# A change to a kernel

A Trainium2 kernel in raw Bass. Each change is traced through the code before it is run; then its result is given, and at the end why.

## The inputs

From the reference program:

~~~python
kernel_name = 'mk_pixart_seq_d1_seqx_r4_915f68'
~~~

The reference program's inputs, by name, type and shape:

~~~text
x: float32 [4, 512, 256]
cond_1024: float32 [4, 256]
ctx_768: float32 [4, 512, 192]
L0_xcond_ln1_w: float32 [256]
L0_xcond_ln1_b: float32 [256]
L0_xcond_g1_w: float32 [256, 256]
L0_xcond_g1_b: float32 [256]
L0_xcond_b1_w: float32 [256, 256]
L0_xcond_b1_b: float32 [256]
L0_xcond_ln2_w: float32 [256]
L0_xcond_ln2_b: float32 [256]
L0_xcond_g2_w: float32 [256, 256]
L0_xcond_g2_b: float32 [256]
L0_xcond_b2_w: float32 [256, 256]
L0_xcond_b2_b: float32 [256]
L0_xcond_sa_wq: float32 [256, 1024]
L0_xcond_sa_wkv: float32 [256, 2048]
L0_xcond_sa_wo: float32 [1024, 256]
L0_xcond_sa_bo: float32 [256]
L0_xcond_ca_lnc_w: float32 [192]
L0_xcond_ca_lnc_b: float32 [192]
L0_xcond_ca_wq: float32 [256, 1024]
L0_xcond_ca_wkv: float32 [192, 2048]
L0_xcond_ca_wo: float32 [1024, 256]
L0_xcond_ca_bo: float32 [256]
L0_xcond_ff_w1: float32 [256, 1024]
L0_xcond_ff_b1: float32 [1024]
L0_xcond_ff_w2: float32 [1024, 256]
L0_xcond_ff_b2: float32 [256]
~~~

## The kernel

This version passes the check below. Parts that the changes do not touch are left out, as marked.

~~~python
import concourse.bass as bass
from concourse import mybir
from contextlib import ExitStack
F32 = mybir.dt.float32
F32R = mybir.dt.float32r
I32 = mybir.dt.int32
ALU = mybir.AluOpType
ACT = mybir.ActivationFunctionType
AX = mybir.AxisListType
NB = 4
N = 512
TT = N // 128
D = 256
KT = D // 128
DC = 192
CK = DC // KT
DH = 64
H = 16
NP = H // 2
FF = 4 * D
FT = FF // 128
EPS = 1e-5
NEWTON = 3
RSQRT_GUESS = float(0x5F3759DF)
QKV = 3 * 128
WQKV = KT * QKV
WPACK = WQKV + D
PAIRS = 2 * NP * NB
QUADS = PAIRS // 2
FIRST = -4
JOBS = 2 * QUADS
SCALE = DH ** -0.5
LOADS = (5, 7)
def build(nc, x_d, ctx_d, pack_d, cond_d, ada_d, cols_d, ctxln_d, rows_d, w1_d, w2_d, rope_d, out_d):
    stack = ExitStack()
    with stack:
        attention_only = ExitStack()
        def sb(name, shape, dt=F32, where=stack):
            return where.enter_context(nc.sbuf_tensor(name, shape, dt))
        def sem(name):
            return stack.enter_context(nc.semaphore(name))
# ... lines 42 to 54 left out
        mean_var = sb("mean_var", [128, TT, 2])
        rstd = sb("rstd", [128, TT])
        var_eps = sb("var_eps", [128, TT])
        newton = sb("newton", [128, TT])
        centre = sb("centre", [128, TT])
        z = sb("z", [128, TT, D])
        def asb(name, shape, dt=F32):
            return sb(name, shape, dt, attention_only)
        ctx_hi = asb("ctx_hi", [128, NB, KT, N], F32R)
# ... lines 64 to 100 left out
        ps = stack.enter_context(nc.psum_tensor("ps", [128, 8, N], F32))
        sum_ps = ps[:, 0, :]
        o_ps = sum_ps
        av_ps = ps[:, 1, :]
        max_ps = ps[:, 2, :]
        job_ps = (ps[:, 3, :], ps[:, 4, :])
        side_ps = (ps[:, 5, :], ps[:, 6, :])
        def ln_ps(n, r):
            return ps[:, (7, 6 if n == LAST else 1)[r], :]
        def score_ps(i):
            return ps[:, 2 * (i % 2):2 * (i % 2) + 2, :]
        def peak_ps(i):
            return ps[:, 4 + 2 * (i % 2):6 + 2 * (i % 2), :]
        ada_in = sem("ada_in")
        ada2_in = sem("ada2_in")
# ... lines 116 to 121 left out
        ada_mm = sem("ada_mm")
        ada_step = sem("ada_step")
        rope_wide = sem("rope_wide")
        rope_turned = sem("rope_turned")
        rope_kept = sem("rope_kept")
        ln_step = sem("ln_step")
        ln_newton = sem("ln_newton")
        ln_rows = sem("ln_rows")
        ln_turned = sem("ln_turned")
        ln_scaled = sem("ln_scaled")
        ln_split = sem("ln_split")
        biased = sem("biased")
        w_loaded = sem("w_loaded")
# ... lines 135 to 152 left out
        av_kept = sem("av_kept")
# ... lines 154 to 174 left out
        X, C = 0, 1
        order = [(X, b, 0) for b in range(NB)]
        order += [(C, b, 0) for b in range(NB)]
        order += [(X, b, 0) for b in range(NB)]
        order += [(X, b, 1) for b in range(NB)]
        LAST = len(order) - 1
        def norm_of(kind, sublayer, b):
            return NB + b if kind == C else (b, 2 * NB + b, 3 * NB + b)[sublayer]
        stats_in = {-3: 1, -1: 2, 1: 3, 5: 4, 7: 5, 9: 6, 11: 7}
        for b in range(NB):
            stats_in[QUADS - 5 + 2 * b] = norm_of(X, 1, b)
            stats_in[2 * QUADS - 5 + 2 * b] = norm_of(X, 2, b)
        del stats_in[2 * QUADS + 1]
        turned_in = {p + 1: n for p, n in stats_in.items()}
        STATS = 2 * TT + 2
        STEPS = 4 * NEWTON + 2
        ADA_STEPS = 4 * KT
        split_in = {8 * w + dp: (w + 1, m) for w in range(NP - 1) for m, dp in enumerate((3, 4, 6, 9))}
        def source(n):
            kind, b, _ = order[n]
            return (x[:, b, :, :], 128) if kind == X else (ctx_in[:, :, :], CK)
        def quad(u):
            w, b = divmod(u, NB)
            return w, b, w // (NP // 2)
        def is_pair(g):
            return 0 <= g < PAIRS
        def is_quad(u):
            return 0 <= u < QUADS
        def is_job(j):
            return 0 <= j < JOBS
        def loads_until(w):
            return 16 * sum(LOADS[i // (NP // 2)] for i in range(w + 1))
        def invert_root(eng, n):
            eng.wait_ge(ln_step, STATS * (n + 1))
            at = STEPS * n
            for k in range(NEWTON):
                if k > 0:
                    eng.wait_ge(ln_newton, at)
                eng.tensor_tensor(newton[:, :], rstd[:, :], rstd[:, :], ALU.mult).then_inc(ln_newton, 1)
                eng.wait_ge(ln_newton, at + 1)
                eng.tensor_tensor(newton[:, :], newton[:, :], var_eps[:, :], ALU.mult).then_inc(ln_newton, 1)
                eng.wait_ge(ln_newton, at + 2)
                eng.tensor_scalar(newton[:, :], newton[:, :], -0.5, 1.5, ALU.mult, ALU.add).then_inc(ln_newton, 1)
                eng.wait_ge(ln_newton, at + 3)
                eng.tensor_tensor(rstd[:, :], newton[:, :], rstd[:, :], ALU.mult).then_inc(ln_newton, 1)
                at += 4
            eng.wait_ge(ln_newton, at)
            eng.tensor_tensor(newton[:, :], mean_var[:, :, 0], rstd[:, :], ALU.mult).then_inc(ln_newton, 1)
            eng.wait_ge(ln_newton, at + 1)
            eng.tensor_scalar(centre[:, :], newton[:, :], -1.0, None, ALU.mult).then_inc(ln_newton, 1)
        block = stack.enter_context(nc.Block())
        @block.sync
        def _(sp):
            def load_weights(w):
                raw = w_raw.rearrange("p m (k a c) -> p m k a c", k=KT, a=2)
                for a in range(2):
# ... lines 231 to 247 left out
            def load_ctx(b):
                sp.dma_start(ctx_in[:, :, :], ctx_d[b].rearrange("(t p) d -> p t d", p=128)).then_inc(ctx_loaded, 16)
# ... lines 250 to 269 left out
            for p in range(FIRST, PAIRS):
                if is_job(p + 4):
                    land(p + 4)
                if p % 8 == 1 and p // 8 < NP - 1:
                    w = p // 8
                    sp.wait_ge(w_split, 4 * w + 4)
                    load_weights(w + 1)
                n = turned_in.get(p)
                if n is not None and order[n][0] == C and order[n][1] + 1 < NB:
                    sp.wait_ge(ln_rows, TT * (n + 1))
                    load_ctx(order[n][1] + 1)
                if p == PAIRS - 6:
                    sp.wait_ge(w_split, 4 * NP)
                    sp.dma_start(w1_raw[:, :, :], w1_d).then_inc(ffw_loaded, 16)
# ... lines 284 to 290 left out
        def _(pool):
            pool.memset(ident[:, :], 0.0).then_inc(const_ready, 1)
            pool.memset(zero[:, :], 0.0).then_inc(const_ready, 1)
            pool.memset(pick[:, :].bitcast(F32), 1.0).then_inc(const_ready, 1)
            pool.memset(neg_max[:, :, :, :], 0.0).then_inc(const_ready, 1)
            pool.memset(ones[:, :], 1.0).then_inc(const_ready, 1)
            pool.wait_ge(const_ready, 5)
            pool.affine_select(out=ident[:, :], in_=ident[:, :], compare_op=ALU.not_equal, fill=1.0,
                               base=0, pattern=[[-1, 128]], channel_multiplier=1).then_inc(const_ready, 1)
            def add_probs(g, i):
                if i == 1:
                    pool.wait_ge(exped, 4 * g + 2)
                    if g > 1:
                        pool.wait_ge(summed, g - 1)
                    elif g == 0:
                        pool.wait_ge(rope_wide, 2)
                    pool.tensor_tensor(acc[:, g % 2, :, :], probs[:, 0, :, :], probs[:, 1, :, :], ALU.add)\
                        .then_inc(added, 1)
                else:
                    pool.wait_ge(exped, 4 * g + i + 1)
                    pool.wait_ge(added, 3 * g + i - 1)
                    pool.tensor_tensor(acc[:, g % 2, :, :], acc[:, g % 2, :, :], probs[:, i, :, :], ALU.add).then_inc(added, 1)
            def rotate(j):
                pool.wait_ge(roped, 2 * j + 2)
                if j > 0:
                    pool.wait_ge(landed, 128 * j)
                else:
                    pool.wait_ge(rope_turned, 1)
                pool.tensor_tensor(eo[:, 0, :], tmp[:, 0, 0, :], tmp[:, 1, 1, :], ALU.subtract).then_inc(rotated, 1)
                pool.tensor_tensor(eo[:, 1, :], tmp[:, 0, 1, :], tmp[:, 1, 0, :], ALU.add).then_inc(rotated, 1)
            def add_bias(n):
                b = order[n][1]
                sublayer = sum(1 for kind, _, _ in order[:n] if kind == X) // NB
                pool.wait_ge(ln_rows, TT * (n + 1))
                pool.tensor_tensor(x[:, b, :, :], x[:, b, :, :],
                                   bias_rows[:, sublayer, :].unsqueeze(1).broadcast_to([128, TT, D]),
                                   ALU.add).then_inc(biased, 1)
            def period(p):
                if is_pair(p):
                    add_probs(p, 1)
                    add_probs(p, 2)
                n = stats_in.get(p)
                if n is not None:
                    invert_root(pool, n)
                if is_pair(p):
                    add_probs(p, 3)
                if is_job(p + 4):
                    rotate(p + 4)
                if n is not None and order[n][0] == X:
                    add_bias(n)
            pool.wait_ge(rows_in, 16)
            add_bias(0)
            for p in range(FIRST, PAIRS + 1):
                period(p)
            add_bias(LAST)
        @block.scalar
        def _(act):
            act.preload_act_table_set("natural_log_exp_and_others")
            act.dma_start(cond[:, :, :], cond_d).then_inc(ada_in, 16)
            act.dma_start(ada_w[:, 0:2, :, :], ada_d[:, 0:2]).then_inc(ada_in, 16)
            act.dma_start(cols[:, :], cols_d).then_inc(cols_in, 16)
            act.dma_start(rope_rows[:, 0, :, :], rope_d[:, 0, :, 2, 0:32]).then_inc(rope_in, 16)
            act.dma_start(rope_rows[:, 1, :, :], rope_d[:, 1, :, 2, 32:64]).then_inc(rope_in, 16)
            act.dma_start(ada_w[:, 2:4, :, :], ada_d[:, 2:4]).then_inc(ada2_in, 16)
            act.dma_start(ctx_ln[:, :, :], ctxln_d).then_inc(cols_in, 16)
            act.dma_start(bias_rows[:, :, :], rows_d.partition_broadcast(128)).then_inc(rows_in, 16)
            def norm_rows(n):
                src, rows = source(n)
                act.wait_ge(ln_newton, STEPS * (n + 1))
                if n > 0:
                    act.wait_ge(ln_split, 2 * n)
                for tt in range(TT):
                    act.activation(z[:, tt, 0:KT * rows], src[:, tt, :], ACT.Identity, bias=centre[:, tt:tt + 1],
                                   scale=rstd[:, tt:tt + 1]).then_inc(ln_rows, 1)
            def norm(n, r):
                kind, b, ada = order[n]
                rows = source(n)[1]
                act.wait_ge(ln_turned, 2 * n + 2)
                if kind == X:
                    scale, shift = ada_scale[:, ada, r, b:b + 1], ada_shift[:, ada, r, b:b + 1]
                else:
                    scale, shift = ctx_ln[:, 0, r:r + 1], ctx_ln[:, 1, r:r + 1]
                high = (xn_hi if kind == X else ctx_hi)[0:rows, b, r, :]
                turned_rows = ln_ps(n, r)[0:rows, :]
                act.activation(y[0:rows, r, :], turned_rows, ACT.Identity, bias=shift, scale=scale)
                act.activation(high, turned_rows, ACT.Identity, bias=shift, scale=scale).then_inc(ln_scaled, 1)
            def split_weights(w, m):
                act.wait_ge(w_loaded, loads_until(w))
                if w > 0:
                    last = NB * w - 1
                    if m == 0:
                        act.wait_ge(projected, 4 * last + 2)
                    elif m == 1:
                        act.wait_ge(projected, 4 * last + 4)
                    elif m == 2:
                        act.wait_ge(v_projected, 2 * last + 2)
                    else:
                        act.wait_ge(o_projected, 2 * last + 2)
                if m < 2:
                    for kt in range(KT):
                        c = slice(kt * D, (kt + 1) * D)
                        copied = act.copy(w_hi[:, m, c].rearrange("p (e a f) -> p e a f", e=2, a=4),
                                          w_raw[:, m, c].rearrange("p (a e f) -> p e a f", e=2, a=4))
                    copied.then_inc(w_high, 1)
                else:
                    act.copy(w_hi[:, m, :], w_raw[:, m, :]).then_inc(w_high, 1)
            def exp(g, i):
                act.wait_ge(scored, 4 * g + i + 1)
                if g > 0:
                    act.wait_ge(averaged, 4 * (g - 1) + i + 1)
                    act.wait_ge(added, 3 * (g - 1) + max(i, 1))
                act.activation(probs[:, i, :, :], score_ps(i), ACT.Exp, scale=SCALE).then_inc(exped, 1)
            def guess_inverse(g):
                act.wait_ge(summed, g + 1)
                if g > 0:
                    act.wait_ge(inverted, g)
                act.activation(inv[:, :], sum_ps, ACT.Ln).then_inc(logged, 1)
                act.wait_ge(logged, g + 1)
                act.activation(inv[:, :], inv[:, :], ACT.Exp, scale=-1.0).then_inc(guessed, 1)
            def high_qk(g):
                act.wait_ge(landed, 128 * (2 * (g // 2) + 2))
                if g >= 2:
                    act.wait_ge(scored, 4 * (g - 2) + 4)
                act.copy(hi[:, g % 2, :, :], raw_qk[:, g % 4, :, :]).then_inc(qk_high, 1)
            def keep_av(g):
                act.wait_ge(averaged, 4 * g + 4)
                if g > 0:
                    act.wait_ge(o_ready, g)
                act.copy(av[:, :], av_ps).then_inc(av_kept, 1)
            def keep_max(g):
                act.wait_ge(max_turned, g + 1)
                if g > 0:
                    act.wait_ge(scored, 4 * (g - 1) + 4)
                act.copy(max_rows[:, :], max_ps).then_inc(max_kept, 1)
            def high_o(g):
                act.wait_ge(o_ready, g + 1)
                if g >= 2:
                    act.wait_ge(o_projected, 2 * (g // 2))
                act.copy(o_hi[:, g % 2, :], o_ps).then_inc(o_high, 1)
            def keep_v(u, r):
                act.wait_ge(v_projected, 2 * u + r + 1)
                if u >= 2:
                    act.wait_ge(averaged, 4 * (2 * u - 3) + 4)
                act.copy(v[:, u % 2, 2 * r:2 * r + 2, :],
                         side_ps[r].rearrange("p (t d) -> p t d", t=2)).then_inc(v_kept, 1)
            def split_ffw(m, c):
                cut = slice(c * N, (c + 1) * N)
                if m == 0:
                    act.wait_ge(v_projected, 2 * QUADS)
                    act.wait_ge(ffw_loaded, 16)
                    high, raw = w1_hi.rearrange("p k f -> p (k f)"), w1_raw.rearrange("p k f -> p (k f)")
# ... lines 442 to 445 left out
            def period(p):
                u = p // 2
                if is_pair(p):
                    for i in range(TT):
                        exp(p, i)
                if is_pair(p - 1):
                    guess_inverse(p - 1)
                if is_pair(p + 2):
                    high_qk(p + 2)
                if is_pair(p - 1):
                    high_o(p - 1)
                if is_pair(p):
                    keep_av(p)
                n = turned_in.get(p)
                if n is not None:
                    norm(n, 0)
                    norm(n, 1)
                if is_pair(p + 1):
                    keep_max(p + 1)
                if p in stats_in:
                    norm_rows(stats_in[p])
                if p % 2 == 1 and is_quad(u + 1):
                    keep_v(u + 1, 0)
                    keep_v(u + 1, 1)
                if p in split_in:
                    split_weights(*split_in[p])
                if p in (PAIRS - 2, PAIRS - 1):
                    for c in range(4):
                        split_ffw(p - PAIRS + 2, c)
            split_weights(0, 0)
            act.wait_ge(rope_in, 32)
            for s in range(2):
                act.copy(eo[:, s, :].rearrange("p (t h f) -> p t h f", t=TT, h=4),
                         rope_rows[:, s, :, :].unsqueeze(2).broadcast_to([128, TT, 4, 32])).then_inc(rope_wide, 1)
            act.wait_ge(rope_turned, 1)
            act.copy(rope[:, :, :], ps[:, 1:3, :]).then_inc(rope_kept, 1)
            split_weights(0, 1)
            norm_rows(0)
            act.wait_ge(cols_in, 32)
            act.wait_ge(ada_step, ADA_STEPS)
            norm(0, 0)
            norm(0, 1)
            split_weights(0, 2)
            split_weights(0, 3)
            act.wait_ge(ada_step, 2 * ADA_STEPS)
            for p in range(FIRST, PAIRS + 1):
                period(p)
            def mlp(b):
                for f in range(FT):
                    act.wait_ge(hid_mm, 8 * b + f + 1)
                    if f >= 4:
                        act.wait_ge(hid_split, 8 * b + f - 3)
                    act.activation(hid[:, f % 4, :], ps[:, f % 4, :], ACT.Gelu,
                                   bias=cols[:, 8 * KT + f:8 * KT + f + 1]).then_inc(hid_ready, 1)
            norm_rows(LAST)
            mlp(0)
            norm(LAST, 0)
            norm(LAST, 1)
            for b in range(1, NB):
                mlp(b)
        @block.tensor
        def _(pe):
            def modulate(a):
                pe.wait_ge(*((ada_in, 32), (ada2_in, 16))[a])
                for m in (2 * a, 2 * a + 1):
                    for kt in range(KT):
                        for kc in range(KT):
                            mm = pe.matmul(side_ps[a][:, (m * KT + kt) * NB:(m * KT + kt + 1) * NB],
                                           ada_w[:, m, kc, kt * 128:(kt + 1) * 128], cond[:, kc, :],
                                           start=(kc == 0), stop=(kc == KT - 1))
                mm.then_inc(ada_mm, 1)
            def turn_rope():
                pe.wait_ge(const_ready, 6)
                pe.wait_ge(rope_wide, 2)
                for s in range(2):
                    for tt in range(TT):
                        mm = pe.transpose(ps[:, 1 + s, tt * 128:(tt + 1) * 128],
                                          eo[:, s, tt * 128:(tt + 1) * 128], ident[:, :])
                mm.then_inc(rope_turned, 1)
            def parts(out, a_hi, a_lo, b_hi, b_lo, first=True, last=True):
                pe.matmul(out, a_hi, b_hi, start=first, stop=False)
                pe.matmul(out, a_hi, b_lo, start=False, stop=False)
                return pe.matmul(out, a_lo, b_hi, start=False, stop=last)
            def norm(n, r):
                rows = source(n)[1]
                if r == 0:
                    pe.wait_ge(ln_rows, TT * (n + 1))
                out = ln_ps(n, r)
                for tt in range(TT):
                    mm = pe.transpose(out[0:rows, tt * 128:(tt + 1) * 128],
                                      z[:, tt, r * rows:(r + 1) * rows], ident[:, :])
                mm.then_inc(ln_turned, 1)
            def project(j):
                u, k = divmod(j, 2)
                w, b, phase = quad(u)
                pe.wait_ge(w_split, 4 * w + k + 1)
                pe.wait_ge(ln_split, 2 * norm_of(X, phase, b) + 2)
                if k == 1 and phase == 1:
                    pe.wait_ge(ln_split, 2 * norm_of(C, 0, b) + 2)
                    rows, a_hi, a_lo = CK, ctx_hi, ctx_lo
                else:
                    rows, a_hi, a_lo = 128, xn_hi, xn_lo
                for e in range(2):
                    if 0 < j < 4:
                        pe.wait_ge(roped, 2 * (j - 1) + e + 1)
                    for kt in range(KT):
                        c = slice(kt * 256 + e * 128, kt * 256 + (e + 1) * 128)
                        mm = parts(job_ps[e], w_hi[0:rows, k, c], w_lo[0:rows, k, c],
                                   a_hi[0:rows, b, kt, :], a_lo[0:rows, b, kt, :], kt == 0, kt == KT - 1)
                    mm.then_inc(projected, 1)
            def project_v(u, r):
                w, b, phase = quad(u)
                if r == 0:
                    pe.wait_ge(w_split, 4 * w + 3)
                    if u == 0:
                        pe.wait_ge(ada_step, 2 * ADA_STEPS)
                rows, a_hi, a_lo = (CK, ctx_hi, ctx_lo) if phase == 1 else (128, xn_hi, xn_lo)
                for t in range(2):
                    cut = slice((2 * r + t) * 128, (2 * r + t + 1) * 128)
                    for kt in range(KT):
                        c = slice(kt * 256, (kt + 1) * 256)
                        mm = parts(side_ps[r][:, t * D:(t + 1) * D], a_hi[0:rows, b, kt, cut], a_lo[0:rows, b, kt, cut],
                                   w_hi[0:rows, 2, c], w_lo[0:rows, 2, c], kt == 0, kt == KT - 1)
                mm.then_inc(v_projected, 1)
            def project_out(u, r):
                w = quad(u)[0]
                if r == 0:
                    pe.wait_ge(o_low, 2 * u + 2)
                    pe.wait_ge(w_split, 4 * w + 4)
                if u == QUADS - 1:
                    pe.wait_ge(o_added, 2 * (u - 1) + r + 1)
                for t in range(2):
                    cut = slice((2 * r + t) * 128, (2 * r + t + 1) * 128)
                    for a in range(2):
                        c = slice(a * D, (a + 1) * D)
                        mm = parts(side_ps[r][:, t * D:(t + 1) * D], o_hi[:, a, cut], o_lo[:, a, cut],
                                   w_hi[:, 3, c], w_lo[:, 3, c], a == 0, a == 1)
                mm.then_inc(o_projected, 1)
            def side_free(p, r):
                u = p // 2
                if p % 2 == 0 and is_quad(u - 1):
                    pe.wait_ge(o_added, 2 * (u - 1) + r + 1)
                if p % 2 == 1 and is_quad(u + 1):
                    pe.wait_ge(v_kept, 2 * (u + 1) + r + 1)
            def score(g, kt):
                if kt == 0:
                    pe.wait_ge(qk_low, g + 1)
                    pe.wait_ge(max_kept, g + 1)
                    if g > 0:
                        pe.wait_ge(av_kept, g)
                    if g > 1:
                        pe.wait_ge(o_low, g - 1)
                    if g - 1 in turned_in:
                        pe.wait_ge(ln_scaled, 2 * turned_in[g - 1] + 2)
                if kt >= 2:
                    pe.wait_ge(exped, 4 * g + kt - 1)
                cut = slice(kt * 128, (kt + 1) * 128)
                out = score_ps(kt)
                half = (slice(0, DH), slice(DH, 128))
                q_hi, k_hi = hi[:, g % 2, 0, :], hi[:, g % 2, 1, :]
                q_lo, k_lo = lo[:, g % 4, 0, :], lo[:, g % 4, 1, :]
                for h in range(2):
                    pe.matmul(out[:, h, :], pick[half[h], :], max_rows[half[h], :], start=True, stop=False)
                for h in range(2):
                    pe.matmul(out[:, h, :], k_hi[half[h], cut], q_hi[half[h], :], start=False, stop=False)
                for h in range(2):
                    pe.matmul(out[:, h, :], k_hi[half[h], cut], q_lo[half[h], :], start=False, stop=False)
                for h in range(2):
                    mm = pe.matmul(out[:, h, :], k_lo[half[h], cut], q_hi[half[h], :], start=False, stop=True)
                mm.then_inc(scored, 1)
            def peak(g, i):
                p = g - 1
                if i == 0:
                    pe.wait_ge(qk_high, g + 1)
                    if is_job(p + 3):
                        pe.wait_ge(roped, 2 * (p + 3) + 2)
                if i < 2:
                    side_free(p - 1, i)
                    if i == 1 and p - 1 in turned_in:
                        pe.wait_ge(ln_scaled, 2 * turned_in[p - 1] + 1)
                else:
                    pe.wait_ge(maxed, 4 * g + i - 1)
                cut = slice(i * 128, (i + 1) * 128)
                out = peak_ps(i)
                for h in range(2):
                    half = slice(DH * h, DH * h + DH)
                    mm = pe.matmul(out[:, h, :], hi[half, g % 2, 0, cut], hi[half, g % 2, 1, :], start=True, stop=True)
                mm.then_inc(peaked, 1)
            def turn_max(g):
# ... lines 635 to 662 left out
            def period(p):
                u = p // 2
                for i in range(TT):
                    if is_pair(p):
                        score(p, i)
                    if is_pair(p + 1):
                        peak(p + 1, i)
                if is_pair(p - 1):
                    total(p - 1)
                if is_pair(p):
                    for kt in range(TT):
                        average(p, kt)
                if is_pair(p + 1):
                    turn_max(p + 1)
                n = turned_in.get(p)
                if n is not None:
                    if is_pair(p):
                        pe.wait_ge(av_kept, p + 1)
                    norm(n, 0)
                    norm(n, 1)
                out_first = n is not None and order[n][0] == X
                if not out_first and is_job(p + 4):
                    project(p + 4)
                if p % 2 == 0 and is_quad(u - 1):
                    project_out(u - 1, 0)
                    project_out(u - 1, 1)
                if out_first and is_job(p + 4):
                    project(p + 4)
                if p % 2 == 1 and is_quad(u + 1):
                    project_v(u + 1, 0)
                    project_v(u + 1, 1)
            turn_rope()
            norm(0, 0)
            norm(0, 1)
            modulate(0)
            modulate(1)
            for p in range(FIRST, PAIRS + 1):
                period(p)
            def mlp(b):
                pe.wait_ge(ln_split, 2 * (norm_of(X, 2, 0) + b) + 2)
                def hidden(f):
                    if f >= 4:
                        pe.wait_ge(hid_ready, 8 * b + f - 3)
                    cut = slice(f * 128, (f + 1) * 128)
                    for kt in range(KT):
                        mm = parts(ps[:, f % 4, :], w1_hi[:, kt, cut], w1_lo[:, kt, cut],
                                   xn_hi[:, b, kt, :], xn_lo[:, b, kt, :], kt == 0, kt == KT - 1)
                    mm.then_inc(hid_mm, 1)
                def down(f):
                    if f == 0 and b > 0:
                        pe.wait_ge(y_added, b)
                    pe.wait_ge(hid_split, 8 * b + f + 1)
                    for tt in range(TT):
                        out = ps[:, 4 + tt // 2, tt % 2 * D:(tt % 2 + 1) * D]
                        cut = slice(tt * 128, (tt + 1) * 128)
                        high, low = hid_hi[:, f % 4, cut], hid_lo[:, f % 4, cut]
                        for n, (a, c) in enumerate(((high, w2_hi), (high, w2_lo), (low, w2_hi))):
                            mm = pe.matmul(out, a, c[:, f, :], start=(f == 0 and n == 0 and tt % 2 == 0),
                                           stop=(f == FT - 1 and n == 2), skip_group_check=True)
                    mm.then_inc(y_step, 1)
                for f in range(3):
                    hidden(f)
                pe.wait_ge(ffw_split, 8)
                for f in range(FT):
                    if f + 3 < FT:
                        hidden(f + 3)
                    down(f)
            pe.wait_ge(ffw_split, 4)
            pe.wait_ge(o_added, 2 * QUADS)
            pe.wait_ge(ln_scaled, 2 * LAST)
            mlp(0)
            norm(LAST, 0)
# ... lines 735 to 738 left out
        def _(dve):
# ... lines 740 to 744 left out
            def modulate(a):
                dve.wait_ge(ada_mm, a + 1)
                dve.wait_ge(cols_in, 32)
                for kt in range(KT):
                    dve.tensor_scalar(ada_g1[:, a, kt, :], gamma(a, kt), col(4 * a + 2, kt), 1.0, ALU.add, ALU.add)\
                       .then_inc(ada_step, 1)
                at = 4 * KT * a + KT
                dve.wait_ge(ada_step, at)
                for kt in range(KT):
                    dve.scalar_tensor_tensor(ada_gb[:, a, kt, :], ada_g1[:, a, kt, :], col(4 * a + 1, kt),
                                             gamma(a, kt, 1), ALU.mult, ALU.add).then_inc(ada_step, 1)
                for kt in range(KT):
                    dve.tensor_scalar(ada_scale[:, a, kt, :], ada_g1[:, a, kt, :], col(4 * a, kt), None, ALU.mult)\
                       .then_inc(ada_step, 1)
                dve.wait_ge(ada_step, at + 2 * KT)
                for kt in range(KT):
                    dve.tensor_scalar(ada_shift[:, a, kt, :], ada_gb[:, a, kt, :], col(4 * a + 3, kt), None, ALU.add)\
                       .then_inc(ada_step, 1)
            def norm_stats(n):
                kind, b, _ = order[n]
                src = source(n)[0]
                if kind == C:
                    dve.wait_ge(ctx_loaded, 16 * (b + 1))
                elif n < NB:
                    dve.wait_ge(x_in[b], 16)
                else:
                    sublayer = (n - NB) // NB
                    dve.wait_ge(o_added, 2 * (NB * (NP // 2 * sublayer - 1) + b) + 2)
                for tt in range(TT):
                    dve.bn_stats(stats[:, tt, :], src[:, tt, :]).then_inc(ln_step, 1)
                dve.wait_ge(ln_step, STATS * n + TT)
                if n > 0:
                    dve.wait_ge(ln_rows, TT * n)
                for tt in range(TT):
                    dve.bn_aggr(mean_var[:, tt, :], stats[:, tt, :]).then_inc(ln_step, 1)
                dve.wait_ge(ln_step, STATS * n + 2 * TT)
                dve.tensor_scalar(var_eps[:, :], mean_var[:, :, 1], EPS, None, ALU.add).then_inc(ln_step, 1)
                dve.wait_ge(ln_step, STATS * n + 2 * TT + 1)
                dve.tensor_scalar(rstd[:, :].bitcast(I32), var_eps[:, :].bitcast(I32), -0.5, RSQRT_GUESS,
                                  ALU.mult, ALU.add).then_inc(ln_step, 1)
            def norm_split(n, r):
                kind, b, _ = order[n]
                rows = source(n)[1]
                high, low = (xn_hi, xn_lo) if kind == X else (ctx_hi, ctx_lo)
                dve.wait_ge(ln_scaled, 2 * n + r + 1)
                dve.tensor_tensor(low[0:rows, b, r, :], y[0:rows, r, :], high[0:rows, b, r, :], ALU.subtract)\
                   .then_inc(ln_split, 1)
            def split_weights(w, m):
                dve.wait_ge(w_high, 4 * w + m + 1)
                if m < 2:
                    for kt in range(KT):
                        c = slice(kt * D, (kt + 1) * D)
                        split = dve.tensor_tensor(w_lo[:, m, c].rearrange("p (e a f) -> p e a f", e=2, a=4),
                                                  w_raw[:, m, c].rearrange("p (a e f) -> p e a f", e=2, a=4),
                                                  w_hi[:, m, c].rearrange("p (e a f) -> p e a f", e=2, a=4),
                                                  ALU.subtract)
                    split.then_inc(w_split, 1)
                else:
                    dve.tensor_tensor(w_lo[:, m, :], w_raw[:, m, :], w_hi[:, m, :], ALU.subtract)\
                       .then_inc(w_split, 1)
            def peak(g, i):
                dve.wait_ge(peaked, 4 * g + i + 1)
                if i == 0:
                    if g == 0:
                        dve.wait_ge(const_ready, 6)
                    else:
                        dve.wait_ge(max_turned, g)
                dve.tensor_reduce(neg_max[:, i, :, 0], peak_ps(i), AX.X, ALU.max, negate=True).then_inc(maxed, 1)
            def normalise(g):
                dve.wait_ge(guessed, g + 1)
                dve.scalar_tensor_tensor(o_ps, sum_ps, -1.0, inv[:, :], ALU.mult, ALU.mult).then_inc(corrected, 1)
                dve.wait_ge(corrected, g + 1)
                dve.scalar_tensor_tensor(o_ps, o_ps, 2.0, inv[:, :], ALU.add, ALU.mult).then_inc(inverted, 1)
                dve.wait_ge(inverted, g + 1)
                dve.wait_ge(av_kept, g + 1)
                dve.tensor_tensor(o_ps, o_ps, av[:, :], ALU.mult).then_inc(o_ready, 1)
            def low_o(g):
                dve.wait_ge(o_high, g + 1)
                dve.tensor_tensor(o_lo[:, g % 2, :], o_ps, o_hi[:, g % 2, :], ALU.subtract).then_inc(o_low, 1)
            def low_qk(g):
                dve.wait_ge(qk_high, g + 1)
                dve.tensor_tensor(lo[:, g % 4, :, :], raw_qk[:, g % 4, :, :], hi[:, g % 2, :, :], ALU.subtract)\
                   .then_inc(qk_low, 1)
            def rotate(j, e):
                dve.wait_ge(projected, 2 * j + e + 1)
                if j == 0:
                    dve.wait_ge(rope_kept, 1)
                elif e == 0:
                    dve.wait_ge(rotated, 2 * j)
                dve.tensor_tensor(tmp[:, e, :, :], job_ps[e].unsqueeze(1).broadcast_to([128, 2, N]), rope[:, :, :],
                                  ALU.mult).then_inc(roped, 1)
            def add_out(u, r):
                _, b, phase = quad(u)
                if r == 0:
                    dve.wait_ge(biased, NB * phase + b + 1)
                dve.wait_ge(o_projected, 2 * u + r + 1)
                rows = x[:, b, 2 * r:2 * r + 2, :]
                dve.tensor_tensor(rows, side_ps[r].rearrange("p (t d) -> p t d", d=D), rows, ALU.add)\
                   .then_inc(o_added, 1)
# ... lines 844 to 849 left out
                   .then_inc(ffw_split, 1)
            def period(p):
                u = p // 2
                if is_pair(p + 1):
                    for i in range(TT):
                        peak(p + 1, i)
                stats_now = p in stats_in
                if stats_now:
                    norm_stats(stats_in[p])
                if is_pair(p - 1):
                    normalise(p - 1)
                    low_o(p - 1)
                if not stats_now and is_pair(p + 2):
                    low_qk(p + 2)
                n = turned_in.get(p)
                out_first = False
                if n is not None:
                    norm_split(n, 0)
                    norm_split(n, 1)
                    out_first = order[n][0] == X
                if not out_first and is_job(p + 4):
                    rotate(p + 4, 0)
                    rotate(p + 4, 1)
                if stats_now and is_pair(p + 2):
                    low_qk(p + 2)
                if p % 2 == 0 and is_quad(u - 1):
                    add_out(u - 1, 0)
                    add_out(u - 1, 1)
                if out_first and is_job(p + 4):
                    rotate(p + 4, 0)
                    rotate(p + 4, 1)
                if p in split_in:
                    split_weights(*split_in[p])
                if p in (PAIRS - 2, PAIRS - 1):
                    for c in range(4):
                        split_ffw(p - PAIRS + 2, c)
            norm_stats(0)
            invert_root(dve, 0)
            split_weights(0, 0)
            split_weights(0, 1)
            modulate(0)
            norm_split(0, 0)
            norm_split(0, 1)
            modulate(1)
            split_weights(0, 2)
            split_weights(0, 3)
            for p in range(FIRST, PAIRS + 1):
                period(p)
            def mlp(b):
                for f in range(FT):
                    dve.wait_ge(hid_ready, 8 * b + f + 1)
                    if f >= 4:
                        dve.wait_ge(y_step, 8 * b + f - 3)
                    dve.tensor_copy(hid_hi[:, f % 4, :], hid[:, f % 4, :]).then_inc(hid_rounded, 1)
                    dve.wait_ge(hid_rounded, 8 * b + f + 1)
                    dve.tensor_tensor(hid_lo[:, f % 4, :], hid[:, f % 4, :], hid_hi[:, f % 4, :], ALU.subtract)\
                       .then_inc(hid_split, 1)
                dve.wait_ge(biased, 2 * NB + b + 1)
                dve.wait_ge(y_step, 8 * b + 8)
                rows = x[:, b, :, :].rearrange("p t d -> p (t d)")
                dve.tensor_tensor(rows, ps[:, 4:6, :].rearrange("p a n -> p (a n)"), rows, ALU.add)\
                   .then_inc(y_added, 1)
            norm_stats(LAST)
            invert_root(dve, LAST)
            mlp(0)
            norm_split(LAST, 0)
            norm_split(LAST, 1)
            for b in range(1, NB):
                mlp(b)
def rotation_table():
    import numpy as np
    inv = np.float32(1.0) / np.float32(10000.0) ** (np.arange(0, DH, 2, dtype=np.float32) / np.float32(DH))
    angle = np.arange(N, dtype=np.float32)[:, None] * inv[None, :]
    cos, sin = np.cos(angle), np.sin(angle)
    both = np.stack([np.concatenate([cos, cos], 1), np.concatenate([-sin, sin], 1)])
# ... lines 925 to 927 left out
def kernel(**inputs):
    import numpy as np
    import concourse.bacc as bacc
    from concourse.bass_utils import run_bass_kernel_spmd
    def get(name):
        return np.asarray(inputs[name if name in inputs else "L0_xcond_" + name])
    def by_rows(a, tiles):
# ... lines 935 to 972 left out
    args = [nc.dram_tensor(n, a.shape, mybir.dt.from_np(a.dtype), kind="ExternalInput").ap()
            for n, a in arrays.items()]
    out = nc.dram_tensor("out", (NB, N, D), F32, kind="ExternalOutput").ap()
# ... lines 976 to 978 left out
~~~

## The check

Each version is built for the chip and then run in the instruction-level simulator with its race detector on. The run must end, and the outputs must be finite and agree with the reference within bounds. A version can fail by a data race, a semaphore race, a deadlock, NaN or inf, wrong values, a read of memory that it has not written, or a refusal by the build. The simulator fills memory that was never written with NaN and refuses most reads of bytes that still belong to an earlier tile. The race detector takes semaphore waits and drains, with what follows from them, as order. Queue order serves between TensorE's matmuls and transposes, except in the row-tile case below; on another engine it does not order a compute instruction's write after an earlier compute instruction's read, whatever the distance. It also counts as data races, when nothing orders them, two engines on one PSUM bank and 32-partition quadrant, reads included; two matmuls from different row tiles of one tiling mode into one bank and quadrant; and two Pool instructions in which different Q7 cores both read or both write the same 16 partitions, the cores being counted from each operand's start partition. A wait on an engine's compute instruction covers its earlier compute instructions. Most reads of SBUF or PSUM bytes last written under another tensor's name are refused, padding included.

## Change 1, to the kernel above

~~~diff
--- before.py
+++ after.py
@@ -3,7 +3,6 @@
 from contextlib import ExitStack
 F32 = mybir.dt.float32
 F32R = mybir.dt.float32r
-I32 = mybir.dt.int32
 ALU = mybir.AluOpType
 ACT = mybir.ActivationFunctionType
 AX = mybir.AxisListType
@@ -20,8 +19,6 @@
 FF = 4 * D
 FT = FF // 128
 EPS = 1e-5
-NEWTON = 3
-RSQRT_GUESS = float(0x5F3759DF)
 QKV = 3 * 128
 WQKV = KT * QKV
 WPACK = WQKV + D
@@ -106,7 +103,7 @@
         job_ps = (ps[:, 3, :], ps[:, 4, :])
         side_ps = (ps[:, 5, :], ps[:, 6, :])
         def ln_ps(n, r):
-            return ps[:, (7, 6 if n == LAST else 1)[r], :]
+            return ps[:, (6 if n == LAST else 1, 7)[r], :]
         def score_ps(i):
             return ps[:, 2 * (i % 2):2 * (i % 2) + 2, :]
         def peak_ps(i):
@@ -125,6 +122,7 @@
         rope_turned = sem("rope_turned")
         rope_kept = sem("rope_kept")
         ln_step = sem("ln_step")
+        ln_guess = sem("ln_guess")
         ln_newton = sem("ln_newton")
         ln_rows = sem("ln_rows")
         ln_turned = sem("ln_turned")
@@ -180,14 +178,20 @@
         LAST = len(order) - 1
         def norm_of(kind, sublayer, b):
             return NB + b if kind == C else (b, 2 * NB + b, 3 * NB + b)[sublayer]
-        stats_in = {-3: 1, -1: 2, 1: 3, 5: 4, 7: 5, 9: 6, 11: 7}
+        norm_at = {n: (2 * n - 5, 2 * n - 5, 2 * n - 5, True) for n in range(1, NB)}
         for b in range(NB):
-            stats_in[QUADS - 5 + 2 * b] = norm_of(X, 1, b)
-            stats_in[2 * QUADS - 5 + 2 * b] = norm_of(X, 2, b)
-        del stats_in[2 * QUADS + 1]
-        turned_in = {p + 1: n for p, n in stats_in.items()}
-        STATS = 2 * TT + 2
-        STEPS = 4 * NEWTON + 2
+            norm_at[norm_of(C, 0, b)] = (5 + 4 * b, 6 + 4 * b, 7 + 4 * b, False)
+            p = QUADS - 5 + 2 * b
+            norm_at[norm_of(X, 1, b)] = (p, p, p, True)
+        norm_at[norm_of(X, 2, 0)] = (PAIRS - 5, PAIRS - 4, PAIRS - 3, False)
+        norm_at[norm_of(X, 2, 1)] = (PAIRS - 3, PAIRS - 2, PAIRS - 1, False)
+        norm_at[norm_of(X, 2, 2)] = (PAIRS - 1, PAIRS - 1, PAIRS, False)
+        stats_in = {at[0]: n for n, at in norm_at.items()}
+        rows_in_period = {at[1]: n for n, at in norm_at.items()}
+        turned_in = {at[2]: n for n, at in norm_at.items()}
+        low_in = {at[2] + 1: n for n, at in norm_at.items()}
+        STATS = 2 * TT + 1
+        STEPS = 4
         ADA_STEPS = 4 * KT
         split_in = {8 * w + dp: (w + 1, m) for w in range(NP - 1) for m, dp in enumerate((3, 4, 6, 9))}
         def source(n):
@@ -204,24 +208,6 @@
             return 0 <= j < JOBS
         def loads_until(w):
             return 16 * sum(LOADS[i // (NP // 2)] for i in range(w + 1))
-        def invert_root(eng, n):
-            eng.wait_ge(ln_step, STATS * (n + 1))
-            at = STEPS * n
-            for k in range(NEWTON):
-                if k > 0:
-                    eng.wait_ge(ln_newton, at)
-                eng.tensor_tensor(newton[:, :], rstd[:, :], rstd[:, :], ALU.mult).then_inc(ln_newton, 1)
-                eng.wait_ge(ln_newton, at + 1)
-                eng.tensor_tensor(newton[:, :], newton[:, :], var_eps[:, :], ALU.mult).then_inc(ln_newton, 1)
-                eng.wait_ge(ln_newton, at + 2)
-                eng.tensor_scalar(newton[:, :], newton[:, :], -0.5, 1.5, ALU.mult, ALU.add).then_inc(ln_newton, 1)
-                eng.wait_ge(ln_newton, at + 3)
-                eng.tensor_tensor(rstd[:, :], newton[:, :], rstd[:, :], ALU.mult).then_inc(ln_newton, 1)
-                at += 4
-            eng.wait_ge(ln_newton, at)
-            eng.tensor_tensor(newton[:, :], mean_var[:, :, 0], rstd[:, :], ALU.mult).then_inc(ln_newton, 1)
-            eng.wait_ge(ln_newton, at + 1)
-            eng.tensor_scalar(centre[:, :], newton[:, :], -1.0, None, ALU.mult).then_inc(ln_newton, 1)
         block = stack.enter_context(nc.Block())
         @block.sync
         def _(sp):
@@ -274,7 +260,7 @@
                     w = p // 8
                     sp.wait_ge(w_split, 4 * w + 4)
                     load_weights(w + 1)
-                n = turned_in.get(p)
+                n = rows_in_period.get(p)
                 if n is not None and order[n][0] == C and order[n][1] + 1 < NB:
                     sp.wait_ge(ln_rows, TT * (n + 1))
                     load_ctx(order[n][1] + 1)
@@ -329,18 +315,16 @@
                 if is_pair(p):
                     add_probs(p, 1)
                     add_probs(p, 2)
-                n = stats_in.get(p)
-                if n is not None:
-                    invert_root(pool, n)
                 if is_pair(p):
                     add_probs(p, 3)
                 if is_job(p + 4):
                     rotate(p + 4)
+                n = rows_in_period.get(p)
                 if n is not None and order[n][0] == X:
                     add_bias(n)
             pool.wait_ge(rows_in, 16)
             add_bias(0)
-            for p in range(FIRST, PAIRS + 1):
+            for p in range(FIRST, PAIRS + 2):
                 period(p)
             add_bias(LAST)
         @block.scalar
@@ -354,6 +338,11 @@
             act.dma_start(ada_w[:, 2:4, :, :], ada_d[:, 2:4]).then_inc(ada2_in, 16)
             act.dma_start(ctx_ln[:, :, :], ctxln_d).then_inc(cols_in, 16)
             act.dma_start(bias_rows[:, :, :], rows_d.partition_broadcast(128)).then_inc(rows_in, 16)
+            def guess_rstd(n):
+                act.wait_ge(ln_step, STATS * (n + 1))
+                act.activation(rstd[:, :], var_eps[:, :], ACT.Ln).then_inc(ln_guess, 1)
+                act.wait_ge(ln_guess, 2 * n + 1)
+                act.activation(rstd[:, :], rstd[:, :], ACT.Exp, scale=-0.5).then_inc(ln_guess, 1)
             def norm_rows(n):
                 src, rows = source(n)
                 act.wait_ge(ln_newton, STEPS * (n + 1))
@@ -452,21 +441,28 @@
                     guess_inverse(p - 1)
                 if is_pair(p + 2):
                     high_qk(p + 2)
+                n = stats_in.get(p)
+                at_once = n is not None and norm_at[n][3]
+                if at_once:
+                    guess_rstd(n)
+                    norm_rows(n)
                 if is_pair(p - 1):
                     high_o(p - 1)
                 if is_pair(p):
                     keep_av(p)
-                n = turned_in.get(p)
-                if n is not None:
-                    norm(n, 0)
-                    norm(n, 1)
                 if is_pair(p + 1):
                     keep_max(p + 1)
-                if p in stats_in:
-                    norm_rows(stats_in[p])
-                if p % 2 == 1 and is_quad(u + 1):
-                    keep_v(u + 1, 0)
-                    keep_v(u + 1, 1)
+                if n is not None and not at_once:
+                    guess_rstd(n)
+                keeps_v = p % 2 == 1 and is_quad(u + 1)
+                for r in range(2):
+                    if p in turned_in:
+                        norm(turned_in[p], r)
+                    if keeps_v:
+                        keep_v(u + 1, r)
+                n = rows_in_period.get(p)
+                if n is not None and not norm_at[n][3]:
+                    norm_rows(n)
                 if p in split_in:
                     split_weights(*split_in[p])
                 if p in (PAIRS - 2, PAIRS - 1):
@@ -480,6 +476,7 @@
             act.wait_ge(rope_turned, 1)
             act.copy(rope[:, :, :], ps[:, 1:3, :]).then_inc(rope_kept, 1)
             split_weights(0, 1)
+            guess_rstd(0)
             norm_rows(0)
             act.wait_ge(cols_in, 32)
             act.wait_ge(ada_step, ADA_STEPS)
@@ -488,7 +485,7 @@
             split_weights(0, 2)
             split_weights(0, 3)
             act.wait_ge(ada_step, 2 * ADA_STEPS)
-            for p in range(FIRST, PAIRS + 1):
+            for p in range(FIRST, PAIRS + 2):
                 period(p)
             def mlp(b):
                 for f in range(FT):
@@ -497,6 +494,7 @@
                         act.wait_ge(hid_split, 8 * b + f - 3)
                     act.activation(hid[:, f % 4, :], ps[:, f % 4, :], ACT.Gelu,
                                    bias=cols[:, 8 * KT + f:8 * KT + f + 1]).then_inc(hid_ready, 1)
+            guess_rstd(LAST)
             norm_rows(LAST)
             mlp(0)
             norm(LAST, 0)
@@ -530,6 +528,9 @@
                 rows = source(n)[1]
                 if r == 0:
                     pe.wait_ge(ln_rows, TT * (n + 1))
+                    p = norm_at[n][2] if n in norm_at else -1
+                    if p > 0:
+                        pe.wait_ge(av_kept, min(p + 1, PAIRS))
                 out = ln_ps(n, r)
                 for tt in range(TT):
                     mm = pe.transpose(out[0:rows, tt * 128:(tt + 1) * 128],
@@ -596,7 +597,7 @@
                     if g > 1:
                         pe.wait_ge(o_low, g - 1)
                     if g - 1 in turned_in:
-                        pe.wait_ge(ln_scaled, 2 * turned_in[g - 1] + 2)
+                        pe.wait_ge(ln_scaled, 2 * turned_in[g - 1] + 1)
                 if kt >= 2:
                     pe.wait_ge(exped, 4 * g + kt - 1)
                 cut = slice(kt * 128, (kt + 1) * 128)
@@ -622,7 +623,7 @@
                 if i < 2:
                     side_free(p - 1, i)
                     if i == 1 and p - 1 in turned_in:
-                        pe.wait_ge(ln_scaled, 2 * turned_in[p - 1] + 1)
+                        pe.wait_ge(ln_scaled, 2 * turned_in[p - 1] + 2)
                 else:
                     pe.wait_ge(maxed, 4 * g + i - 1)
                 cut = slice(i * 128, (i + 1) * 128)
@@ -674,20 +675,15 @@
                         average(p, kt)
                 if is_pair(p + 1):
                     turn_max(p + 1)
+                if is_job(p + 4):
+                    project(p + 4)
                 n = turned_in.get(p)
                 if n is not None:
-                    if is_pair(p):
-                        pe.wait_ge(av_kept, p + 1)
                     norm(n, 0)
                     norm(n, 1)
-                out_first = n is not None and order[n][0] == X
-                if not out_first and is_job(p + 4):
-                    project(p + 4)
                 if p % 2 == 0 and is_quad(u - 1):
                     project_out(u - 1, 0)
                     project_out(u - 1, 1)
-                if out_first and is_job(p + 4):
-                    project(p + 4)
                 if p % 2 == 1 and is_quad(u + 1):
                     project_v(u + 1, 0)
                     project_v(u + 1, 1)
@@ -696,7 +692,7 @@
             norm(0, 1)
             modulate(0)
             modulate(1)
-            for p in range(FIRST, PAIRS + 1):
+            for p in range(FIRST, PAIRS + 2):
                 period(p)
             def mlp(b):
                 pe.wait_ge(ln_split, 2 * (norm_of(X, 2, 0) + b) + 2)
@@ -779,9 +775,18 @@
                     dve.bn_aggr(mean_var[:, tt, :], stats[:, tt, :]).then_inc(ln_step, 1)
                 dve.wait_ge(ln_step, STATS * n + 2 * TT)
                 dve.tensor_scalar(var_eps[:, :], mean_var[:, :, 1], EPS, None, ALU.add).then_inc(ln_step, 1)
-                dve.wait_ge(ln_step, STATS * n + 2 * TT + 1)
-                dve.tensor_scalar(rstd[:, :].bitcast(I32), var_eps[:, :].bitcast(I32), -0.5, RSQRT_GUESS,
-                                  ALU.mult, ALU.add).then_inc(ln_step, 1)
+            def refine_rstd(n):
+                dve.wait_ge(ln_guess, 2 * n + 2)
+                dve.tensor_tensor(newton[:, :], rstd[:, :], rstd[:, :], ALU.mult).then_inc(ln_newton, 1)
+                dve.wait_ge(ln_newton, STEPS * n + 1)
+                dve.scalar_tensor_tensor(newton[:, :], newton[:, :], -0.5, var_eps[:, :], ALU.mult, ALU.mult)\
+                   .then_inc(ln_newton, 1)
+                dve.wait_ge(ln_newton, STEPS * n + 2)
+                dve.scalar_tensor_tensor(rstd[:, :], newton[:, :], 1.5, rstd[:, :], ALU.add, ALU.mult)\
+                   .then_inc(ln_newton, 1)
+                dve.wait_ge(ln_newton, STEPS * n + 3)
+                dve.scalar_tensor_tensor(centre[:, :], mean_var[:, :, 0], -1.0, rstd[:, :], ALU.mult, ALU.mult)\
+                   .then_inc(ln_newton, 1)
             def norm_split(n, r):
                 kind, b, _ = order[n]
                 rows = source(n)[1]
@@ -853,38 +858,37 @@
                 if is_pair(p + 1):
                     for i in range(TT):
                         peak(p + 1, i)
-                stats_now = p in stats_in
-                if stats_now:
-                    norm_stats(stats_in[p])
+                if p in low_in:
+                    norm_split(low_in[p], 0)
+                    norm_split(low_in[p], 1)
+                n = stats_in.get(p)
+                at_once = n is not None and norm_at[n][3]
+                if n is not None:
+                    norm_stats(n)
+                if at_once:
+                    refine_rstd(n)
                 if is_pair(p - 1):
                     normalise(p - 1)
                     low_o(p - 1)
-                if not stats_now and is_pair(p + 2):
+                if n is None and is_pair(p + 2):
                     low_qk(p + 2)
-                n = turned_in.get(p)
-                out_first = False
-                if n is not None:
-                    norm_split(n, 0)
-                    norm_split(n, 1)
-                    out_first = order[n][0] == X
-                if not out_first and is_job(p + 4):
+                if is_job(p + 4):
                     rotate(p + 4, 0)
                     rotate(p + 4, 1)
-                if stats_now and is_pair(p + 2):
+                if n is not None and is_pair(p + 2):
                     low_qk(p + 2)
+                if n is not None and not at_once:
+                    refine_rstd(n)
                 if p % 2 == 0 and is_quad(u - 1):
                     add_out(u - 1, 0)
                     add_out(u - 1, 1)
-                if out_first and is_job(p + 4):
-                    rotate(p + 4, 0)
-                    rotate(p + 4, 1)
                 if p in split_in:
                     split_weights(*split_in[p])
                 if p in (PAIRS - 2, PAIRS - 1):
                     for c in range(4):
                         split_ffw(p - PAIRS + 2, c)
             norm_stats(0)
-            invert_root(dve, 0)
+            refine_rstd(0)
             split_weights(0, 0)
             split_weights(0, 1)
             modulate(0)
@@ -893,7 +897,7 @@
             modulate(1)
             split_weights(0, 2)
             split_weights(0, 3)
-            for p in range(FIRST, PAIRS + 1):
+            for p in range(FIRST, PAIRS + 2):
                 period(p)
             def mlp(b):
                 for f in range(FT):
@@ -910,7 +914,7 @@
                 dve.tensor_tensor(rows, ps[:, 4:6, :].rearrange("p a n -> p (a n)"), rows, ALU.add)\
                    .then_inc(y_added, 1)
             norm_stats(LAST)
-            invert_root(dve, LAST)
+            refine_rstd(LAST)
             mlp(0)
             norm_split(LAST, 0)
             norm_split(LAST, 1)
~~~

### Trace

1. Hunks in order.
- The `I32`, `NEWTON` and `RSQRT_GUESS` constants are removed.
- `ln_ps` swaps its banks: r=0 now takes bank 1 (6 for LAST) and r=1 takes bank 7.
- Semaphore `ln_guess` is added.
- `norm_at` replaces the fixed table and yields `stats_in`, `rows_in_period`, `turned_in` and `low_in`. STATS becomes 9 and STEPS becomes 4.
- `invert_root` goes; Pool loses its share.
- SP context loads and Pool `add_bias` follow `rows_in_period`.
- ACT gains `guess_rstd` (Ln, Exp), and its period is reordered.
- PE `norm` takes over the `av_kept` wait, the two `ln_scaled` thresholds swap, and `project` moves ahead of `norm`.
- DVE gains `refine_rstd`. `norm_split` moves to `low_in`, one period after the transposes.
- Period loops run to PAIRS+1 = 65.

2. The tables, with PAIRS=64, QUADS=32, LAST=15, as (stats, rows, turned) and then low.
- n=1..3: all at -3, -1, 1; low -2, 0, 2.
- n=4..7: (5,6,7), (9,10,11), (13,14,15), (17,18,19); low 8, 12, 16, 20.
- n=8..11: all at 27, 29, 31, 33; low 28, 30, 32, 34.
- n=12: (59,60,61), low 62.
- n=13: (61,62,63), low 64.
- n=14: (63,63,64), low 65.

No key repeats in any table, so none of the dictionaries loses a norm.

3. Are the new statistics ordered? `guess_rstd(n)` waits `ln_step >= 9(n+1)`, and DVE issues 4 `bn_stats`, 4 `bn_aggr` and one `var_eps`, which is 9. Ln increments `ln_guess` to 2n+1, Exp waits for that, and `refine_rstd` waits for 2n+2. Its four results bring `ln_newton` to 4(n+1), which `norm_rows` awaits. ACT's overwrite of `rstd` follows its own earlier reads: `bn_aggr` waits `ln_rows >= 4n`, and `ln_step` carries that to ACT. The same `ln_rows` wait protects `centre`, `var_eps` and `mean_var`.

The arithmetic is right: newton = -0.5·r²·v, then (newton+1.5)·r, then -mean·r. The `scalar_tensor_tensor` operands are SBUF fp32 tensors on VectorE, and the instruction is already used here.

4. Do the swapped banks collide? Bank 1 is `av_ps` and half of `score_ps(0)`. `norm` waits `av_kept >= min(p+1, 64)`, so at p=27 it waits for 28, which is pair 27's `keep_av`, placed before ACT's `norm`. The next `score(g,0)` waits `ln_scaled` to 2n+1, covering the r=0 reads. Bank 7 belongs to `peak_ps(1)`; `peak(g,1)` waits 2n+2, covering r=1. The r thresholds match the swap.

At startup, bank 1 holds the rope transposes. PE's `norm(0,0)` waits `ln_rows >= 4`, and those ACT instructions come after the `rope_kept` copy; a wait on an engine's compute instruction covers its earlier compute instructions. How `turn_max` waits on the last bank-7 `peak` read is left out.

5. Do projections get their split in time? `project(32)` runs at p=28 and waits `ln_split >= 18`; DVE issues norm 8's split near the start of its period 28, before `rotate(32)`. `project(2)` at p=-2 needs 4, met by low of n=1 at -2. `project(34)` at p=30 needs norm 9, low 30. These close.

6. Do the statistics find their residuals? At p=27, n=8 needs `o_added >= 26`, which is quad 12, added at p=26. n=14 at p=63 needs 62, which is quad 30, added at p=62. n=12 needs 58, quad 28 at p=58. Closed by `add_out(u - 1, r)` one period earlier.

7. Is the z buffer's reuse still satisfiable? `norm_rows(n)` has `act.wait_ge(ln_split, 2 * n)` ahead of its activations, so it needs all splits through n-1. Against the table:
- n=2: rows -1, norm 1 low -2.
- n=5: rows 10, norm 4 low 8.
- n=9: rows 29, norm 8 low 28.
- n=12: rows 60, norm 11 low 34.
- n=13: rows 62, norm 12 low 62; DVE does this split after its peaks and before anything that needs ACT's later work.
- n=14: rows 63, norm 13 low 64. ACT in period 63 therefore needs work that DVE places in period 64.

8. Can DVE reach period 64 while ACT stands in `norm_rows(14)`? ACT period 63 runs `exp(63, i)`, `guess_inverse(62)`, `high_o(62)`, `keep_av(63)`, `guess_rstd(14)`, `norm(13,0)`, `norm(13,1)`, then `norm_rows(14)`, which waits `ln_split >= 28`. Only after that come the lines

`if p in (PAIRS - 2, PAIRS - 1): for c in range(4): split_ffw(p - PAIRS + 2, c)`

for p=63, that is `split_ffw(1, 0..3)`. At this point norms 0 to 12 have produced `ln_split` = 26.

DVE period 63 has no `low_in` entry. It runs `norm_stats(14)` (`ln_rows >= 56`, met by norm 13's rows in 62), `normalise(62)`, `low_o(62)`, and `refine_rstd(14)` (`ln_guess >= 30`, met by `guess_rstd(14)`). Then it runs its own `split_ffw(1, c)` before period 64.

9. Does DVE's `split_ffw(1, c)` depend on ACT's? Its body is partly left out. The printed ends are ACT's `high, raw = w1_hi..., w1_raw...` and DVE's `.then_inc(ffw_split, 1)`. The weight split printed in full, `dve.wait_ge(w_high, 4 * w + m + 1)` followed by raw minus high, shows the scheme, and the MLP consumes `w2_hi` and `w2_lo`. The low part is the remainder of the rounded high part, so DVE must follow ACT's copy of `w2_hi`; the exact wait is unseen, but without one the read of `w2_hi` would be unordered.

The cycle is then: ACT `norm_rows(14)` waits for DVE `norm_split(13, 1)` in period 64; DVE stands in `split_ffw(1, 0)` of period 63, waiting for ACT's `split_ffw(1, 0)`; ACT issues that only after `norm_rows(14)`. Both queues are in order (strict FIFO for ScalarE and VectorE in the Trainium skill's TensorE page), so no later instruction can pass.

10. Could another engine supply the missing increments? Only `norm_split` on DVE increments `ln_split` in the printed lines. Before the change, norm 13 was turned and split in period 62, so `norm_rows(14)` in 63 found 28 reached; the move to `low_in` created the loop.

11. Remaining places. Period 65 runs only `norm_split(14)` on DVE, and the guards skip the rest. `add_bias` keeps its X order through 62 and 63. No unordered access showed in the earlier periods.

12. Weighing: the cycle at period 63 holds on every schedule, subject only to the unseen wait in DVE's `split_ffw`. No earlier fault was found, so the forecast is that the run stops with ACT and DVE waiting on each other.

Verdict before the run: it deadlocks (chance of passing: 5 in 100).

### Result

The version deadlocked.

~~~text
DeadlockException: Deadlock detected!
simulate(): machine quiescent with 23 timeline(s) still parked — deadlock:
  core 0 I-11840: parked on SemWait { wait: SyncWait { sync_type: semaphore, id: 119, ant_name: Some("ln_rows"), wait_mode: sem_ge_imm, wait_value: Some(60), wait_reg: None }, receive_overhead_ns: 12 }
  core 0 I-14752: parked on SemWait { wait: SyncWait { sync_type: semaphore, id: 156, ant_name: Some("ffw_high"), wait_mode: sem_ge_imm, wait_value: Some(5), wait_reg: None }, receive_overhead_ns: 7 }
  core 0 I-1755: parked on SemWait { wait: SyncWait { sync_type: semaphore, id: 119, ant_name: Some("ln_rows"), wait_mode: sem_ge_imm, wait_value: Some(60), wait_reg: None }, receive_overhead_ns: 35 }
[cut]
~~~

## Trying a fix

Steps 8 to 10 found this cycle. The `ffw_high` wait for 5 is likely DVE's `split_ffw(1, 0)`; the two `ln_rows` waits for 60 need `norm_rows(14)`. The rest is cut. Norm 13's split must precede DVE's second `split_ffw`, keeping ACT's order.

~~~diff
--- before.py
+++ after.py
@@ -191,4 +191,5 @@
         turned_in = {at[2]: n for n, at in norm_at.items()}
         low_in = {at[2] + 1: n for n, at in norm_at.items()}
+        del low_in[PAIRS]
         STATS = 2 * TT + 1
         STEPS = 4
@@ -885,4 +886,7 @@
                 if p in split_in:
                     split_weights(*split_in[p])
+                if p == PAIRS - 1:
+                    norm_split(turned_in[p], 0)
+                    norm_split(turned_in[p], 1)
                 if p in (PAIRS - 2, PAIRS - 1):
                     for c in range(4):
~~~

In period 63 DVE finishes `normalise(62)` and `refine_rstd(14)`, so ACT can reach `norm(13, r)` and raise `ln_scaled` to 28. The moved splits then bring `ln_split` to 28, which releases `norm_rows(14)` and after it ACT's `split_ffw(1, c)`. Each split still runs once and in order. The risk is a race or wait in left-out lines that the deadlock hid, above all around the feed-forward weights. Chance of passing: 84 in 100.

The patched version passed the check.

The pass confirms that the cycle is gone and that no second fault showed; the patched version was not run on a chip. The patch cures the fault. It gives up the one-period delay for norm 13 alone, so DVE waits for ACT's `norm(13, r)` within period 63. Of the two steps in "finishes `normalise(62)` and `refine_rstd(14)`", only the first is needed to reach it. Placing ACT's `norm_rows(14)` behind its `split_ffw(1, c)` would also open this circle, as far as the printed lines show; the waits inside ACT's second `split_ffw` are left out.

## Why change 1 failed

The deciding rule is from the code: in-order queues whose waits form a circle. Before the change, norm 13 was turned and split in period 62, ahead of `norm_rows(14)` in 63, which protected these lines. The Trainium skill's hang page names unsatisfiable semaphore waits as a cause of hangs, so a chip would hang too (not run).

The trace in hindsight. Steps 7 and 8 decided it, and both hold. Step 9 rested on left-out lines, the wait inside DVE's `split_ffw`; the message does not name the engine, but its wait on `ffw_high` fits that reading, and the patch, which only moves norm 13's split ahead of that DVE call, bears it out. Step 10's clause that the move to `low_in` created the loop leaves out that the new table also turns norm 13 in 63 instead of 62. With only one of the two moves the split would fall in DVE's period 63, ahead of `split_ffw(1, 0)`, which is where the patched version puts it. Step 4's remark on `turn_max` and bank 7 stays unseen; that the patched version passes with the same bank swap fits its finding. The trace named no second fault, and the run of the patched version showed none.

To carry over. When a change moves one engine's step into a later period, recheck every wait on that step's semaphore. List what the producing engine must finish before reaching it, and see whether any of that waits for work queued behind the waiter.
